# A change to a kernel

A Trainium2 kernel in Tile for eight cores. Each change is traced through the code before it is run; then its result is given, and at the end why.

## The inputs

From the reference program:

~~~python
kernel_name = 'mk_cond_seq_d2_seqx_r8_6b625c'
~~~

The reference program's inputs, by name, type and shape, before any split over the cores:

~~~text
x: bfloat16 [16, 128, 144]
cond_1152: bfloat16 [16, 144]
L0_cond_Wq: bfloat16 [144, 144]
L0_cond_Wk: bfloat16 [144, 144]
L0_cond_Wv: bfloat16 [144, 144]
L0_cond_Wp: bfloat16 [144, 144]
L0_cond_bp: bfloat16 [144]
L0_cond_W1: bfloat16 [144, 576]
L0_cond_b1: bfloat16 [576]
L0_cond_W2: bfloat16 [576, 144]
L0_cond_b2: bfloat16 [144]
L0_cond_Wa: bfloat16 [144, 864]
L0_cond_ba: bfloat16 [864]
L1_cond_W_qkv: bfloat16 [144, 432]
L1_cond_b_qkv: bfloat16 [432]
L1_cond_W_proj: bfloat16 [144, 144]
L1_cond_b_proj: bfloat16 [144]
L1_cond_W_fc1: bfloat16 [144, 576]
L1_cond_b_fc1: bfloat16 [576]
L1_cond_W_fc2: bfloat16 [576, 144]
L1_cond_b_fc2: bfloat16 [144]
L1_cond_W_ada: bfloat16 [144, 864]
L1_cond_b_ada: bfloat16 [864]
~~~

## The kernel

This version passes the check below.

~~~python
import numpy as np
import ml_dtypes
from concourse import mybir, bass
AF = mybir.ActivationFunctionType
ALU = mybir.AluOpType
AX = mybir.AxisListType
BF = mybir.dt.bfloat16
F32 = mybir.dt.float32
NEG = -1.0e30
def input_shard_spec():
    return {"x": (("core_a", "core_b", "hbm"), None, None),
            "cond_1152": (("core_a", "core_b", "hbm"), None)}
def _consts():
    a = np.zeros((128, 128 * 7), np.float32)
    p = np.arange(128)
    a[p, p] = 1.0
    for i in range(4):
        a[p % 32 == i, 128 * (1 + i):128 * (2 + i)] = -1.0
    q, k = np.meshgrid(p, p, indexing="ij")
    a[:, 640:768] = np.where(k > q, NEG, 0.0)
    a[:, 768:896] = np.where(q > k, NEG, 0.0)
    return a.astype(ml_dtypes.bfloat16)
def kernel(tc, ins, outs):
    nc = tc.nc
    V, S, G, T = nc.vector, nc.scalar, nc.gpsimd, nc.tensor
    out = outs[0]
    with tc.sbuf_pool(name="sb", bufs=1) as sb, \
         tc.psum_pool(name="pr", bufs=1) as pr, tc.psum_pool(name="ps", bufs=6) as ps:
        def st(name, shape, dt=BF):
            return sb.tile(shape, dt, name=name)
        def bank(shape, dt=F32):
            return ps.tile(shape, dt, name="bank", tag="bank")
        cst = nc.inline_tensor(_consts(), "cst")
        x = st("x", [128, 2, 144])
        cT = st("cT", [72, 2, 2])
        C = st("C", [128, 896])
        W = [dict() for _ in range(2)]
        nm = [dict(a="L0_cond_Wa", ba="L0_cond_ba", p="L0_cond_Wp", bp="L0_cond_bp", f1="L0_cond_W1", bf1="L0_cond_b1",
                   f2="L0_cond_W2", bf2="L0_cond_b2"),
              dict(a="L1_cond_W_ada", ba="L1_cond_b_ada", p="L1_cond_W_proj", bp="L1_cond_b_proj", f1="L1_cond_W_fc1",
                   bf1="L1_cond_b_fc1", f2="L1_cond_W_fc2", bf2="L1_cond_b_fc2")]
        for l in range(2):
            W[l]["a"] = st(f"wa{l}", [73, 2, 864])
            W[l]["qkv"] = st(f"wqkv{l}", [73, 2, 432])
            W[l]["p"] = st(f"wp{l}", [73, 2, 144])
            W[l]["f1"] = st(f"wf1{l}", [73, 2, 576])
            W[l]["f2"] = st(f"wf2{l}", [128, 4, 144])
            W[l]["f2t"] = st(f"wf2t{l}", [65, 144])
        def ck(ap):
            return ap.rearrange("(p k) n -> p k n", k=2)
        def row(ap):
            return ap.rearrange("(o n) -> o n", o=1)
        t0 = S.preload_act_table(AF.Exp)
        nc.sync.dma_start(out=cT[:], in_=ins["cond_1152"][:, :].rearrange("b (p k) -> p b k", k=2))
        S.dma_start(out=x[:], in_=ins["x"][:, :, :].rearrange("b t c -> t b c"))
        G.dma_start(out=C[:], in_=cst[:, :])
        nc.sync.dma_start(out=W[0]["a"][0:72], in_=ck(ins["L0_cond_Wa"][:, :]))
        S.dma_start(out=W[0]["a"][72:73, 0, :], in_=row(ins["L0_cond_ba"][:]))
        for i, n in enumerate(("Wq", "Wk", "Wv")):
            nc.sync.dma_start(out=W[0]["qkv"][0:72, :, 144 * i:144 * (i + 1)], in_=ck(ins["L0_cond_" + n][:, :]))
        nc.sync.dma_start(out=W[0]["p"][0:72], in_=ck(ins["L0_cond_Wp"][:, :]))
        def late_loads(l, qkv):
            n = nm[l]
            if qkv:
                nc.sync.dma_start(out=W[l]["a"][0:72], in_=ck(ins[n["a"]][:, :]))
                nc.sync.dma_start(out=W[l]["a"][72:73, 0, :], in_=row(ins[n["ba"]][:]))
                nc.sync.dma_start(out=W[l]["qkv"][0:72], in_=ck(ins["L1_cond_W_qkv"][:, :]))
                nc.sync.dma_start(out=W[l]["qkv"][72:73, 0, :], in_=row(ins["L1_cond_b_qkv"][:]))
                nc.sync.dma_start(out=W[l]["p"][0:72], in_=ck(ins[n["p"]][:, :]))
            nc.sync.dma_start(out=W[l]["p"][72:73, 0, :], in_=row(ins[n["bp"]][:]))
            nc.sync.dma_start(out=W[l]["f1"][0:72, :, 0:576], in_=ck(ins[n["f1"]][:, :]))
            nc.sync.dma_start(out=W[l]["f1"][72:73, 0, 0:576], in_=row(ins[n["bf1"]][:]))
            nc.sync.dma_start(out=W[l]["f2"][:], in_=ins[n["f2"]][0:512, :].rearrange("(k p) n -> p k n", p=128))
            nc.sync.dma_start(out=W[l]["f2t"][0:64], in_=ins[n["f2"]][512:576, :])
            nc.sync.dma_start(out=W[l]["f2t"][64:65], in_=row(ins[n["bf2"]][:]))
        late_loads(0, False)
        late_loads(1, True)
        zz = st("zz", [128, 512])
        V.memset(zz[:], 0.0)
        dm = pr.tile([128, 512], F32, name="dm")
        def warm(n, lhs=None, rhs=None):
            for _ in range(n):
                r = zz[:] if rhs is None else rhs
                T.matmul(dm[:, 0:r.shape[-1]], lhsT=zz[:, 0:128] if lhs is None else lhs, rhs=r, start=True, stop=True,
                         skip_group_check=True)
        sT = st("sT", [73, 2, 2])
        V.memset(sT[64:73], 1.0)
        nhalf = st("nhalf", [128, 1], F32)
        V.memset(nhalf[:], -0.5)
        warm(7)
        sB = [st(f"sB{b}", [73, 2, 128]) for b in range(2)]
        hT, ctxT, Vt, mp, aTt = {}, {}, {}, {}, {}
        qp, kp = [None, None], [None, None]
        for l in range(2):
            qp[l] = st(f"qp{l}", [73, 2, 8, 32])
            kp[l] = st(f"kp{l}", [73, 2, 2, 8, 32])
            for b in range(2):
                for i in range(2):
                    hT[l, i, b] = st(f"hT{l}{i}{b}", [73, 2, 128])
                ctxT[l, b] = st(f"ctxT{l}{b}", [73, 2, 128])
                Vt[l, b] = st(f"V{l}{b}", [128, 16, 10])
                mp[l, b] = st(f"mp{l}{b}", [128, 128])
                aTt[l, b] = st(f"aTt{l}{b}", [65, 128])
        def memsets(l):
            E = V if l == 0 else G
            E.memset(kp[l][:], 0.0)
            E.memset(qp[l][:], 0.0)
            for b in range(2):
                G.memset(hT[l, 0, b][64:73, 0, :], 1.0)
            for b in range(2):
                G.memset(Vt[l, b][:, :, 9:10], 1.0)
                G.memset(mp[l, b][:], 0.0)
            for b in range(2):
                G.memset(ctxT[l, b][64:73, 0, :], 1.0)
                G.memset(hT[l, 1, b][64:73, 0, :], 1.0)
                G.memset(aTt[l, b][64:65, :], 1.0)
        memsets(0)
        ident = C[:, 0:128]
        e = st("ec", [72, 2, 2], F32)
        S.activation(e[:], cT[:], AF.Exp, scale=-1.0)
        V.tensor_scalar(e[:], e[:], 1.0, None, ALU.add)
        V.reciprocal(e[:], e[:])
        V.tensor_tensor(sT[0:72].rearrange("p k b -> p b k"), e[:], cT[:], ALU.mult)
        mods = {}
        Wg = {}
        def setup(l, i):
            wa = W[l]["a"]
            pm = bank([72, 2, 2, 2])
            for a, kind in enumerate((3 * i, 3 * i + 1)):
                for ch in range(2):
                    o = wa[:, :, kind * 144:kind * 144 + 144].rearrange("p k (n c) -> p k c n", c=2)
                    T.matmul(pm[:, a, ch, :], lhsT=o[0:73, 0, ch], rhs=sT[0:73, 0, :], start=True, stop=False)
                    T.matmul(pm[:, a, ch, :], lhsT=o[0:72, 1, ch], rhs=sT[0:72, 1, :], start=False, stop=True)
            m = st(f"mods{l}{i}", [72, 2, 2, 2], F32)
            V.tensor_copy(m[:, 0:1], pm[:, 0:1])
            V.tensor_scalar(m[:, 1:2], pm[:, 1:2], 1.0, None, ALU.add)
            mods[l, i] = m
        def setup_pad(l):
            r = 72 if l == 0 else 73
            w = W[l]["qkv"]
            kv = w[:, :, 144:288].rearrange("p k (g v c) -> p k g v c", g=8, v=2)
            if l == 0:
                V.tensor_copy(qp[l][0:72, :, :, 0:18], w[0:72, :, 0:144].rearrange("p k (g c) -> p k g c", g=8))
                for v in range(2):
                    V.tensor_copy(kp[l][0:72, :, v, :, 9 * v:9 * v + 9], kv[0:72, :, :, v])
                return
            for ch in range(2):
                r = 73 - ch
                G.tensor_copy(qp[l][0:r, ch, :, 0:18], w[0:r, ch, 0:144].rearrange("p (g c) -> p g c", g=8))
                for v in range(2):
                    G.tensor_copy(kp[l][0:r, ch, v, :, 9 * v:9 * v + 9], kv[0:r, ch, :, v])
        def setup_g(l):
            wa = W[l]["a"]
            if l == 0:
                for b in range(2):
                    G.tensor_copy(sB[b][:], sT[:, :, b:b + 1].to_broadcast([73, 2, 128]))
            wa0 = wa[0:73, 0, :].rearrange("p (s k n) -> p s k n", s=2, k=3)[:, :, 2, :]
            wa1 = wa[0:72, 1, :].rearrange("p (s k n) -> p s k n", s=2, k=3)[:, :, 2, :]
            for b in range(2):
                pg = bank([128, 2, 144])
                T.matmul(pg[:], lhsT=sB[b][0:73, 0, :], rhs=wa0, start=True, stop=False)
                T.matmul(pg[:], lhsT=sB[b][0:72, 1, :], rhs=wa1, start=False, stop=True)
                g = st(f"g{l}{b}", [128, 2, 144])
                S.copy(g[:], pg[:])
                wp = st(f"wpg{l}{b}", [73, 2, 144])
                for ch in range(2):
                    r = 73 if ch == 0 else 72
                    G.tensor_tensor(wp[0:r, ch], W[l]["p"][0:r, ch], g[0:r, 0], ALU.mult)
                w2 = st(f"w2g{l}{b}", [128, 4, 144])
                for kk in range(4):
                    G.tensor_tensor(w2[:, kk], W[l]["f2"][:, kk], g[:, 1], ALU.mult)
                w2t = st(f"w2tg{l}{b}", [65, 144])
                G.tensor_tensor(w2t[:], W[l]["f2t"][:], g[0:65, 1], ALU.mult)
                Wg[l, b] = (wp, w2, w2t)
        xr = []
        xrt = pr.tile([128, 2, 144], F32, name="xr")
        for b in range(2):
            xr.append(xrt[:, b, :])
        def ln(l, i, b, src):
            stt = st(f"bs{l}{i}{b}", [128, 6], F32)
            ag = st(f"ag{l}{i}{b}", [128, 2], F32)
            rs = st(f"rs{l}{i}{b}", [128, 1], F32)
            xn = st(f"xn{l}{i}{b}", [128, 144])
            V.bn_stats(stt[:], src)
            V.bn_aggr(ag[:], stt[:])
            G.tensor_scalar(rs[:], ag[:, 1:2], 1e-6, None, ALU.add)
            G.tensor_tensor(rs[:], rs[:], nhalf[:], ALU.pow)
            V.tensor_scalar(xn[:], src, ag[:, 0:1], rs[:], ALU.subtract, ALU.mult)
            pt = bank([72, 2, 128], BF)
            xc = xn[:].rearrange("p (n c) -> p c n", c=2)
            for ch in range(2):
                T.transpose(pt[:, ch, :], xc[:, ch], ident)
            h = hT[l, i, b]
            m = mods[l, i]
            V.tensor_scalar(h[0:72, 0, :], pt[:, 0, :], m[:, 1, 0, b:b + 1], m[:, 0, 0, b:b + 1], ALU.mult, ALU.add)
            S.activation(h[0:72, 1, :], pt[:, 1, :], AF.Identity, scale=m[:, 1, 1, b:b + 1], bias=m[:, 0, 1, b:b + 1])
            return h
        QT, KT = {}, {}
        def qkv(l, b, h):
            r0 = 72 if l == 0 else 73
            qv = qp[l][:].rearrange("p k (g m) c -> p k g (m c)", g=2)
            kv = kp[l][:].rearrange("p k v (g m) c -> p k v g (m c)", g=2)
            qt = st(f"qt{l}{b}", [128, 2, 128])
            kt = st(f"kt{l}{b}", [128, 2, 2, 128])
            pq = bank([128, 2, 128])
            for g in range(2):
                T.matmul(pq[:, g, :], lhsT=qv[0:r0, 0, g], rhs=h[0:r0, 0, :], start=True, stop=False)
                T.matmul(pq[:, g, :], lhsT=qv[0:72, 1, g], rhs=h[0:72, 1, :], start=False, stop=True)
            S.copy(qt[:], pq[:])
            for v in range(2):
                pk = bank([128, 2, 128])
                for g in range(2):
                    T.matmul(pk[:, g, :], lhsT=kv[0:r0, 0, v, g], rhs=h[0:r0, 0, :], start=True, stop=False)
                    T.matmul(pk[:, g, :], lhsT=kv[0:72, 1, v, g], rhs=h[0:72, 1, :], start=False, stop=True)
                (V.tensor_copy if v == 0 else S.copy)(kt[:, v], pk[:])
            QT[l, b], KT[l, b] = qt, kt
        def vproj(l, b, h):
            r0 = 72 if l == 0 else 73
            pv = bank([128, 16, 9])
            T.matmul(pv[:], lhsT=h[0:r0, 0, :], rhs=W[l]["qkv"][0:r0, 0, 288:432], start=True, stop=False)
            T.matmul(pv[:], lhsT=h[0:72, 1, :], rhs=W[l]["qkv"][0:72, 1, 288:432], start=False, stop=True)
            S.copy(Vt[l, b][:, :, 0:9], pv[:])
        def scores(l, b):
            qt, kt = QT[l, b], KT[l, b]
            m = mp[l, b]
            mk = C[:, 640:768].rearrange("p (o k) -> p o k", o=1).to_broadcast([128, 4, 128])
            banks = [bank([128, 4, 128]) for _ in range(4)]
            if l == 0:
                for j in range(4):
                    T.matmul(banks[j][:], lhsT=ident, rhs=mk, start=True, stop=False, skip_group_check=True)
            for i in range(4):
                g, v = i // 2, i % 2
                for j in range(4):
                    p0 = 32 * j
                    T.matmul(banks[j][:, i, :], lhsT=qt[p0:p0 + 18, g, :], rhs=kt[p0:p0 + 18, v, g, :],
                             start=l == 1, stop=True, skip_group_check=True)
            for j in range(4):
                V.tensor_reduce(m[:, 32 * j:32 * j + 4], banks[j][:], axis=AX.X, op=ALU.max)
        PT = {}
        def probs(l, b):
            qt, kt = QT[l, b], KT[l, b]
            mT = st(f"mT{l}{b}", [128, 128])
            for hf in range(2):
                p0 = 64 * hf
                pm = bank([128, 128], BF)
                T.transpose(pm[p0:p0 + 64, :], mp[l, b][:, p0:p0 + 64], ident)
                S.copy(mT[p0:p0 + 64, :], pm[p0:p0 + 64, :])
            pT = st(f"pT{l}{b}", [128, 4, 4, 128])
            mk = C[:, 768:896].rearrange("p (o k) -> p o k", o=1).to_broadcast([128, 4, 128])
            banks = [bank([128, 4, 128]) for _ in range(4)]
            for hf in range(2):
                js = (2 * hf, 2 * hf + 1)
                if l == 0:
                    for j in js:
                        T.matmul(banks[j][:], lhsT=ident, rhs=mk, start=True, stop=False, skip_group_check=True)
                for i in range(4):
                    g, v = i // 2, i % 2
                    for j in js:
                        p0 = 32 * j
                        T.matmul(banks[j][:, i, :], lhsT=kt[p0:p0 + 18, v, g, :], rhs=qt[p0:p0 + 18, g, :],
                                 start=l == 1 and i == 0, stop=False, skip_group_check=True)
                for i in range(4):
                    for j in js:
                        p0 = 32 * j
                        T.matmul(banks[j][:, i, :], lhsT=C[p0:p0 + 4, 128 * (1 + i):128 * (2 + i)], rhs=mT[p0:p0 + 4, :],
                                 start=False, stop=True, skip_group_check=True)
                for j in js:
                    with tc.issue_after(tables[-1].ins):
                        last["exp"] = S.activation(pT[:, j], banks[j][:], AF.Exp, scale=1.0 / 3.0)
            PT[l, b] = pT
        def attn_out(l, b):
            pT = PT[l, b]
            po = bank([128, 16, 10])
            for j in range(4):
                for i in range(4):
                    g, v = i // 2, i % 2
                    hd = g * 8 + j * 2 + v
                    T.matmul(po[:, hd, :], lhsT=pT[:, j, i, :], rhs=Vt[l, b][:, hd, :], start=True, stop=True)
            rc = st(f"rc{l}{b}", [128, 16, 1], F32)
            V.reciprocal(rc[:], po[:, :, 9:10])
            cx = st(f"cx{l}{b}", [128, 16, 9])
            V.tensor_tensor(cx[:], po[:, :, 0:9], rc[:].to_broadcast([128, 16, 9]), ALU.mult)
            pt = bank([72, 2, 128], BF)
            cxf = cx[:].rearrange("p h d -> p (h d)").rearrange("p (n c) -> p c n", c=2)
            for ch in range(2):
                T.transpose(pt[:, ch, :], cxf[:, ch], ident)
            V.tensor_copy(ctxT[l, b][0:72], pt[:])
            wp = Wg[l, b][0]
            T.matmul(xr[b], lhsT=ctxT[l, b][0:73, 0, :], rhs=wp[0:73, 0, :], start=False, stop=False, skip_group_check=True)
            T.matmul(xr[b], lhsT=ctxT[l, b][0:72, 1, :], rhs=wp[0:72, 1, :], start=False, stop=True, skip_group_check=True)
        def mlp(l, b, h):
            fn = AF.Silu if l == 0 else AF.Gelu_apprx_tanh
            w1 = W[l]["f1"]
            p1 = bank([128, 4, 128])
            p2 = bank([64, 128])
            aT = st(f"aT{l}{b}", [128, 4, 128])
            for c in (4, 0, 1, 2, 3):
                o = p1[:, c, :] if c < 4 else p2[:]
                n = 128 if c < 4 else 64
                T.matmul(o, lhsT=w1[0:73, 0, 128 * c:128 * c + n], rhs=h[0:73, 0, :], start=True, stop=False)
                T.matmul(o, lhsT=w1[0:72, 1, 128 * c:128 * c + n], rhs=h[0:72, 1, :], start=False, stop=True)
            with tc.issue_after(tables[-1].ins):
                S.activation(aTt[l, b][0:64, :], p2[:], fn)
                last["act"] = S.activation(aT[:], p1[:], fn)
            _, w2, w2t = Wg[l, b]
            for c in range(4):
                T.matmul(xr[b], lhsT=aT[:, c, :], rhs=w2[:, c, :], start=False, stop=False, skip_group_check=True)
            T.matmul(xr[b], lhsT=aTt[l, b][:], rhs=w2t[:], start=False, stop=True, skip_group_check=True)
        last = {}
        tables = []
        def table(fn, key):
            with tc.issue_after(last[key].ins):
                tables.append(S.preload_act_table(fn))
        tables.append(t0)
        setup(0, 0)
        setup_pad(0)
        T.matmul(xrt[:], lhsT=ident, rhs=x[:], start=True, stop=True, skip_group_check=True)
        for l in range(2):
            hs = [ln(l, 0, b, x[:, b, :] if l == 0 else xr[b]) for b in range(2)]
            for b in range(2):
                qkv(l, b, hs[b])
                scores(l, b)
            for b in range(2):
                vproj(l, b, hs[b])
                probs(l, b)
            table(AF.Silu if l == 0 else AF.Gelu_apprx_tanh, "exp")
            if l == 0:
                setup_g(0)
                setup(0, 1)
                memsets(1)
                setup_pad(1)
            for b in range(2):
                attn_out(l, b)
            hs = [ln(l, 1, b, xr[b]) for b in range(2)]
            if l == 0:
                setup(1, 0)
            for b in range(2):
                mlp(l, b, hs[b])
            if l == 0:
                table(AF.Exp, "act")
                setup_g(1)
                setup(1, 1)
        mine = [st(f"mine{b}", [128, 144]) for b in range(2)]
        every = [st(f"every{b}", [128, 8, 144]) for b in range(2)]
        for b in range(2):
            (V.tensor_copy if b == 0 else S.copy)(mine[b][:], xr[b])
        with tc.collective(replica_groups=[list(range(8))], shared_outs=[e[:] for e in every], sems=2) as cc:
            for b in range(2):
                cc.remote_dma_broadcast_einops(every[b][:], mine[b][:], remote_sem=cc.sems[b], repeat="R p f -> S p R f")
            for b in range(2):
                cc.wait_inc(cc.sems[b], 16, acquire=[every[b][:]])
        ov = out[:, :, :].rearrange("(r b) t c -> b t r c", b=2)
        nc.sync.dma_start(out=ov[0], in_=every[0][:])
        nc.scalar.dma_start(out=ov[1], in_=every[1][:])
~~~

## The check

Each version is built for the chip and then run in the instruction-level simulator with its race detector on. The run must end, and the outputs must be finite and agree with the reference within bounds. A version can fail by a data race, a semaphore race, a deadlock, NaN or inf, wrong values, a read of memory that it has not written, or a refusal by the build. The simulator fills memory that was never written with NaN and refuses most reads of bytes that still belong to an earlier tile. Tile gives a tile its slot at its first write; tiles of one tag take their slots in the order in which the code first writes them, while other ready work may be reordered; a deadlock over slots is found when the kernel is built.

## Change 1, to the kernel above

~~~diff
--- before.py
+++ after.py
@@ -50,7 +50,7 @@
             return ap.rearrange("(p k) n -> p k n", k=2)
         def row(ap):
             return ap.rearrange("(o n) -> o n", o=1)
-        t0 = S.preload_act_table(AF.Exp)
+        S.preload_act_table(AF.Exp)
         nc.sync.dma_start(out=cT[:], in_=ins["cond_1152"][:, :].rearrange("b (p k) -> p b k", k=2))
         S.dma_start(out=x[:], in_=ins["x"][:, :, :].rearrange("b t c -> t b c"))
         G.dma_start(out=C[:], in_=cst[:, :])
@@ -77,17 +77,14 @@
         late_loads(1, True)
         zz = st("zz", [128, 512])
         V.memset(zz[:], 0.0)
-        dm = pr.tile([128, 512], F32, name="dm")
-        def warm(n, lhs=None, rhs=None):
+        def warm(n, cols=512):
+            t = bank([128, 512])
             for _ in range(n):
-                r = zz[:] if rhs is None else rhs
-                T.matmul(dm[:, 0:r.shape[-1]], lhsT=zz[:, 0:128] if lhs is None else lhs, rhs=r, start=True, stop=True,
-                         skip_group_check=True)
+                T.matmul(t[:, 0:cols], lhsT=zz[:, 0:128], rhs=zz[:, 0:cols], start=True, stop=True, skip_group_check=True)
         sT = st("sT", [73, 2, 2])
         V.memset(sT[64:73], 1.0)
         nhalf = st("nhalf", [128, 1], F32)
         V.memset(nhalf[:], -0.5)
-        warm(7)
         sB = [st(f"sB{b}", [73, 2, 128]) for b in range(2)]
         hT, ctxT, Vt, mp, aTt = {}, {}, {}, {}, {}
         qp, kp = [None, None], [None, None]
@@ -101,29 +98,31 @@
                 Vt[l, b] = st(f"V{l}{b}", [128, 16, 10])
                 mp[l, b] = st(f"mp{l}{b}", [128, 128])
                 aTt[l, b] = st(f"aTt{l}{b}", [65, 128])
-        def memsets(l):
+        def memsets(l, part):
             E = V if l == 0 else G
-            E.memset(kp[l][:], 0.0)
-            E.memset(qp[l][:], 0.0)
+            if part == 0:
+                E.memset(kp[l][:], 0.0)
+                E.memset(qp[l][:], 0.0)
+                return
             for b in range(2):
-                G.memset(hT[l, 0, b][64:73, 0, :], 1.0)
-            for b in range(2):
-                G.memset(Vt[l, b][:, :, 9:10], 1.0)
-                G.memset(mp[l, b][:], 0.0)
-            for b in range(2):
-                G.memset(ctxT[l, b][64:73, 0, :], 1.0)
-                G.memset(hT[l, 1, b][64:73, 0, :], 1.0)
-                G.memset(aTt[l, b][64:65, :], 1.0)
-        memsets(0)
+                E.memset(hT[l, 0, b][64:73, 0, :], 1.0)
+                E.memset(Vt[l, b][:, :, 9:10], 1.0)
+                E.memset(mp[l, b][:], 0.0)
+                E.memset(ctxT[l, b][64:73, 0, :], 1.0)
+                E.memset(hT[l, 1, b][64:73, 0, :], 1.0)
+                E.memset(aTt[l, b][64:65, :], 1.0)
         ident = C[:, 0:128]
-        e = st("ec", [72, 2, 2], F32)
-        S.activation(e[:], cT[:], AF.Exp, scale=-1.0)
-        V.tensor_scalar(e[:], e[:], 1.0, None, ALU.add)
-        V.reciprocal(e[:], e[:])
-        V.tensor_tensor(sT[0:72].rearrange("p k b -> p b k"), e[:], cT[:], ALU.mult)
-        mods = {}
-        Wg = {}
-        def setup(l, i):
+        mods, Wg, gt, xr = {}, {}, {}, []
+        for b in range(2):
+            t = pr.tile([128, 144], F32, name=f"xr{b}")
+            xr.append(t)
+        def silu_c():
+            e = st("ec", [72, 2, 2], F32)
+            S.activation(e[:], cT[:], AF.Exp, scale=-1.0)
+            V.tensor_scalar(e[:], e[:], 1.0, None, ALU.add)
+            V.reciprocal(e[:], e[:])
+            V.tensor_tensor(sT[0:72].rearrange("p k b -> p b k"), e[:], cT[:], ALU.mult)
+        def setup_mm(l, i):
             wa = W[l]["a"]
             pm = bank([72, 2, 2, 2])
             for a, kind in enumerate((3 * i, 3 * i + 1)):
@@ -132,218 +131,337 @@
                     T.matmul(pm[:, a, ch, :], lhsT=o[0:73, 0, ch], rhs=sT[0:73, 0, :], start=True, stop=False)
                     T.matmul(pm[:, a, ch, :], lhsT=o[0:72, 1, ch], rhs=sT[0:72, 1, :], start=False, stop=True)
             m = st(f"mods{l}{i}", [72, 2, 2, 2], F32)
-            V.tensor_copy(m[:, 0:1], pm[:, 0:1])
-            V.tensor_scalar(m[:, 1:2], pm[:, 1:2], 1.0, None, ALU.add)
             mods[l, i] = m
-        def setup_pad(l):
-            r = 72 if l == 0 else 73
+            return pm, m
+        def setup(l, i, fast=False):
+            pm, m = setup_mm(l, i)
+            if fast:
+                V.tensor_copy(m[:, 0:1], pm[:, 0:1])
+                V.tensor_scalar(m[:, 1:2], pm[:, 1:2], 1.0, None, ALU.add)
+            else:
+                S.copy(m[:], pm[:])
+                G.tensor_scalar(m[:, 1:2], m[:, 1:2], 1.0, None, ALU.add)
+        def pad_q(l):
+            E, r = (V, 72) if l == 0 else (G, 73)
             w = W[l]["qkv"]
-            kv = w[:, :, 144:288].rearrange("p k (g v c) -> p k g v c", g=8, v=2)
             if l == 0:
                 V.tensor_copy(qp[l][0:72, :, :, 0:18], w[0:72, :, 0:144].rearrange("p k (g c) -> p k g c", g=8))
-                for v in range(2):
-                    V.tensor_copy(kp[l][0:72, :, v, :, 9 * v:9 * v + 9], kv[0:72, :, :, v])
                 return
             for ch in range(2):
                 r = 73 - ch
                 G.tensor_copy(qp[l][0:r, ch, :, 0:18], w[0:r, ch, 0:144].rearrange("p (g c) -> p g c", g=8))
-                for v in range(2):
+        def pad_k(l):
+            kv = W[l]["qkv"][:, :, 144:288].rearrange("p k (g v c) -> p k g v c", g=8, v=2)
+            for v in range(2):
+                if l == 0:
+                    V.tensor_copy(kp[l][0:72, :, v, :, 9 * v:9 * v + 9], kv[0:72, :, :, v])
+                    continue
+                for ch in range(2):
+                    r = 73 - ch
                     G.tensor_copy(kp[l][0:r, ch, v, :, 9 * v:9 * v + 9], kv[0:r, ch, :, v])
-        def setup_g(l):
+        def make_sB():
+            for b in range(2):
+                G.tensor_copy(sB[b][:], sT[:, :, b:b + 1].to_broadcast([73, 2, 128]))
+        def gates(l, b):
             wa = W[l]["a"]
-            if l == 0:
-                for b in range(2):
-                    G.tensor_copy(sB[b][:], sT[:, :, b:b + 1].to_broadcast([73, 2, 128]))
             wa0 = wa[0:73, 0, :].rearrange("p (s k n) -> p s k n", s=2, k=3)[:, :, 2, :]
             wa1 = wa[0:72, 1, :].rearrange("p (s k n) -> p s k n", s=2, k=3)[:, :, 2, :]
-            for b in range(2):
-                pg = bank([128, 2, 144])
-                T.matmul(pg[:], lhsT=sB[b][0:73, 0, :], rhs=wa0, start=True, stop=False)
-                T.matmul(pg[:], lhsT=sB[b][0:72, 1, :], rhs=wa1, start=False, stop=True)
-                g = st(f"g{l}{b}", [128, 2, 144])
-                S.copy(g[:], pg[:])
-                wp = st(f"wpg{l}{b}", [73, 2, 144])
-                for ch in range(2):
-                    r = 73 if ch == 0 else 72
-                    G.tensor_tensor(wp[0:r, ch], W[l]["p"][0:r, ch], g[0:r, 0], ALU.mult)
-                w2 = st(f"w2g{l}{b}", [128, 4, 144])
-                for kk in range(4):
-                    G.tensor_tensor(w2[:, kk], W[l]["f2"][:, kk], g[:, 1], ALU.mult)
-                w2t = st(f"w2tg{l}{b}", [65, 144])
-                G.tensor_tensor(w2t[:], W[l]["f2t"][:], g[0:65, 1], ALU.mult)
-                Wg[l, b] = (wp, w2, w2t)
-        xr = []
-        xrt = pr.tile([128, 2, 144], F32, name="xr")
-        for b in range(2):
-            xr.append(xrt[:, b, :])
-        def ln(l, i, b, src):
+            pg = bank([128, 2, 144])
+            T.matmul(pg[:], lhsT=sB[b][0:73, 0, :], rhs=wa0, start=True, stop=False)
+            T.matmul(pg[:], lhsT=sB[b][0:72, 1, :], rhs=wa1, start=False, stop=True)
+            gt[l, b] = st(f"g{l}{b}", [128, 2, 144])
+            S.copy(gt[l, b][:], pg[:])
+        def fold_p(l, b):
+            g = gt[l, b]
+            wp = st(f"wpg{l}{b}", [73, 2, 144])
+            for ch in range(2):
+                r = 73 - ch
+                G.tensor_tensor(wp[0:r, ch], W[l]["p"][0:r, ch], g[0:r, 0], ALU.mult)
+            Wg[l, b, 0] = wp
+        def fold_2(l, b):
+            g = gt[l, b]
+            w2 = st(f"w2g{l}{b}", [128, 4, 144])
+            for kk in range(4):
+                G.tensor_tensor(w2[:, kk], W[l]["f2"][:, kk], g[:, 1], ALU.mult)
+            w2t = st(f"w2tg{l}{b}", [65, 144])
+            G.tensor_tensor(w2t[:], W[l]["f2t"][:], g[0:65, 1], ALU.mult)
+            Wg[l, b, 1] = (w2, w2t)
+        lnt, QT, KT, PT, SB, TB, MTt, po, cxt, pf, aT = ({} for _ in range(11))
+        def ln_a(l, i, b):
+            src = x[:, b, :] if (l, i) == (0, 0) else xr[b][:]
             stt = st(f"bs{l}{i}{b}", [128, 6], F32)
             ag = st(f"ag{l}{i}{b}", [128, 2], F32)
+            ve = st(f"ve{l}{i}{b}", [128, 1], F32)
             rs = st(f"rs{l}{i}{b}", [128, 1], F32)
-            xn = st(f"xn{l}{i}{b}", [128, 144])
             V.bn_stats(stt[:], src)
             V.bn_aggr(ag[:], stt[:])
-            G.tensor_scalar(rs[:], ag[:, 1:2], 1e-6, None, ALU.add)
-            G.tensor_tensor(rs[:], rs[:], nhalf[:], ALU.pow)
+            V.tensor_scalar(ve[:], ag[:, 1:2], 1e-6, None, ALU.add)
+            G.tensor_tensor(rs[:], ve[:], nhalf[:], ALU.pow)
+            lnt[l, i, b] = (src, ag, rs)
+        def ln_x(l, i, b):
+            src, ag, rs = lnt[l, i, b]
+            xn = st(f"xn{l}{i}{b}", [128, 144])
             V.tensor_scalar(xn[:], src, ag[:, 0:1], rs[:], ALU.subtract, ALU.mult)
-            pt = bank([72, 2, 128], BF)
-            xc = xn[:].rearrange("p (n c) -> p c n", c=2)
+            lnt[l, i, b] = xn
+        def ln_t(l, i, b):
+            xc = lnt[l, i, b][:].rearrange("p (n c) -> p c n", c=2)
+            pts = []
             for ch in range(2):
-                T.transpose(pt[:, ch, :], xc[:, ch], ident)
+                pt = bank([72, 128], BF)
+                T.transpose(pt[:], xc[:, ch], ident)
+                pts.append(pt)
+            lnt[l, i, b] = pts
+        def ln_e(l, i, b):
             h = hT[l, i, b]
             m = mods[l, i]
-            V.tensor_scalar(h[0:72, 0, :], pt[:, 0, :], m[:, 1, 0, b:b + 1], m[:, 0, 0, b:b + 1], ALU.mult, ALU.add)
-            S.activation(h[0:72, 1, :], pt[:, 1, :], AF.Identity, scale=m[:, 1, 1, b:b + 1], bias=m[:, 0, 1, b:b + 1])
-            return h
-        QT, KT = {}, {}
-        def qkv(l, b, h):
+            pt = lnt[l, i, b]
+            V.tensor_scalar(h[0:72, 0, :], pt[0][:], m[:, 1, 0, b:b + 1], m[:, 0, 0, b:b + 1], ALU.mult, ALU.add)
+            S.activation(h[0:72, 1, :], pt[1][:], AF.Identity, scale=m[:, 1, 1, b:b + 1], bias=m[:, 0, 1, b:b + 1])
+        def q_(l, b):
+            h = hT[l, 0, b]
             r0 = 72 if l == 0 else 73
-            qv = qp[l][:].rearrange("p k (g m) c -> p k g (m c)", g=2)
-            kv = kp[l][:].rearrange("p k v (g m) c -> p k v g (m c)", g=2)
-            qt = st(f"qt{l}{b}", [128, 2, 128])
-            kt = st(f"kt{l}{b}", [128, 2, 2, 128])
+            w = qp[l][:].rearrange("p k (g m) c -> p k g (m c)", g=2)
+            QT[l, b] = st(f"qt{l}{b}", [128, 2, 128])
+            KT[l, b] = [st(f"kt{l}{b}{v}", [128, 2, 128]) for v in range(2)]
             pq = bank([128, 2, 128])
             for g in range(2):
-                T.matmul(pq[:, g, :], lhsT=qv[0:r0, 0, g], rhs=h[0:r0, 0, :], start=True, stop=False)
-                T.matmul(pq[:, g, :], lhsT=qv[0:72, 1, g], rhs=h[0:72, 1, :], start=False, stop=True)
-            S.copy(qt[:], pq[:])
-            for v in range(2):
-                pk = bank([128, 2, 128])
-                for g in range(2):
-                    T.matmul(pk[:, g, :], lhsT=kv[0:r0, 0, v, g], rhs=h[0:r0, 0, :], start=True, stop=False)
-                    T.matmul(pk[:, g, :], lhsT=kv[0:72, 1, v, g], rhs=h[0:72, 1, :], start=False, stop=True)
-                (V.tensor_copy if v == 0 else S.copy)(kt[:, v], pk[:])
-            QT[l, b], KT[l, b] = qt, kt
-        def vproj(l, b, h):
+                T.matmul(pq[:, g, :], lhsT=w[0:r0, 0, g], rhs=h[0:r0, 0, :], start=True, stop=False)
+                T.matmul(pq[:, g, :], lhsT=w[0:72, 1, g], rhs=h[0:72, 1, :], start=False, stop=True)
+            S.copy(QT[l, b][:], pq[:])
+        def k_(l, b, v, cp):
+            h = hT[l, 0, b]
+            r0 = 72 if l == 0 else 73
+            w = kp[l][:].rearrange("p k v (g m) c -> p k v g (m c)", g=2)
+            pk = bank([128, 2, 128])
+            for g in range(2):
+                T.matmul(pk[:, g, :], lhsT=w[0:r0, 0, v, g], rhs=h[0:r0, 0, :], start=True, stop=False)
+                T.matmul(pk[:, g, :], lhsT=w[0:72, 1, v, g], rhs=h[0:72, 1, :], start=False, stop=True)
+            cp(KT[l, b][v][:], pk[:])
+        def v_(l, b):
+            h = hT[l, 0, b]
             r0 = 72 if l == 0 else 73
             pv = bank([128, 16, 9])
             T.matmul(pv[:], lhsT=h[0:r0, 0, :], rhs=W[l]["qkv"][0:r0, 0, 288:432], start=True, stop=False)
             T.matmul(pv[:], lhsT=h[0:72, 1, :], rhs=W[l]["qkv"][0:72, 1, 288:432], start=False, stop=True)
             S.copy(Vt[l, b][:, :, 0:9], pv[:])
-        def scores(l, b):
+        mkS = C[:, 640:768].rearrange("p (o k) -> p o k", o=1).to_broadcast([128, 4, 128])
+        mkT = C[:, 768:896].rearrange("p (o k) -> p o k", o=1).to_broadcast([128, 4, 128])
+        def smask(l, b, hf):
+            SB[l, b, hf] = [bank([128, 4, 128]) for _ in range(2)]
+            if l == 0:
+                for t in SB[l, b, hf]:
+                    T.matmul(t[:], lhsT=ident, rhs=mkS, start=True, stop=False, skip_group_check=True)
+        def s_(l, b, hf):
             qt, kt = QT[l, b], KT[l, b]
-            m = mp[l, b]
-            mk = C[:, 640:768].rearrange("p (o k) -> p o k", o=1).to_broadcast([128, 4, 128])
-            banks = [bank([128, 4, 128]) for _ in range(4)]
-            if l == 0:
-                for j in range(4):
-                    T.matmul(banks[j][:], lhsT=ident, rhs=mk, start=True, stop=False, skip_group_check=True)
             for i in range(4):
                 g, v = i // 2, i % 2
-                for j in range(4):
-                    p0 = 32 * j
-                    T.matmul(banks[j][:, i, :], lhsT=qt[p0:p0 + 18, g, :], rhs=kt[p0:p0 + 18, v, g, :],
-                             start=l == 1, stop=True, skip_group_check=True)
-            for j in range(4):
-                V.tensor_reduce(m[:, 32 * j:32 * j + 4], banks[j][:], axis=AX.X, op=ALU.max)
-        PT = {}
-        def probs(l, b):
-            qt, kt = QT[l, b], KT[l, b]
-            mT = st(f"mT{l}{b}", [128, 128])
-            for hf in range(2):
-                p0 = 64 * hf
-                pm = bank([128, 128], BF)
-                T.transpose(pm[p0:p0 + 64, :], mp[l, b][:, p0:p0 + 64], ident)
-                S.copy(mT[p0:p0 + 64, :], pm[p0:p0 + 64, :])
-            pT = st(f"pT{l}{b}", [128, 4, 4, 128])
-            mk = C[:, 768:896].rearrange("p (o k) -> p o k", o=1).to_broadcast([128, 4, 128])
-            banks = [bank([128, 4, 128]) for _ in range(4)]
-            for hf in range(2):
-                js = (2 * hf, 2 * hf + 1)
-                if l == 0:
-                    for j in js:
-                        T.matmul(banks[j][:], lhsT=ident, rhs=mk, start=True, stop=False, skip_group_check=True)
+                for jj in range(2):
+                    p0 = 64 * hf + 32 * jj
+                    T.matmul(SB[l, b, hf][jj][:, i, :], lhsT=qt[p0:p0 + 18, g, :], rhs=kt[v][p0:p0 + 18, g, :],
+                             start=l == 1 and i == 0, stop=True, skip_group_check=True)
+        def mx(l, b, j):
+            V.tensor_reduce(mp[l, b][:, 32 * j:32 * j + 4], SB[l, b, j // 2][j % 2][:], axis=AX.X, op=ALU.max)
+        def mt(l, b, hf, cp):
+            if hf == 0:
+                MTt[l, b] = [st(f"mT{l}{b}{k}", [128, 128]) for k in range(2)]
+            p0 = 64 * hf
+            pm = bank([128, 128], BF)
+            T.transpose(pm[p0:p0 + 64, :], mp[l, b][:, p0:p0 + 64], ident)
+            cp(MTt[l, b][hf][p0:p0 + 64, :], pm[p0:p0 + 64, :])
+        def tmask(l, b, hf):
+            TB[l, b, hf] = [bank([128, 4, 128]) for _ in range(2)]
+            if hf == 0:
+                PT[l, b] = [st(f"pT{l}{b}{j}", [128, 4, 128]) for j in range(4)]
+            if l == 0:
+                for t in TB[l, b, hf]:
+                    T.matmul(t[:], lhsT=ident, rhs=mkT, start=True, stop=False, skip_group_check=True)
+        def t_(l, b, hf):
+            qt, kt, mT = QT[l, b], KT[l, b], MTt[l, b][hf]
+            for i in range(4):
+                g, v = i // 2, i % 2
+                for jj in range(2):
+                    p0 = 64 * hf + 32 * jj
+                    T.matmul(TB[l, b, hf][jj][:, i, :], lhsT=kt[v][p0:p0 + 18, g, :], rhs=qt[p0:p0 + 18, g, :],
+                             start=l == 1 and i == 0, stop=False, skip_group_check=True)
+            for i in range(4):
+                for jj in range(2):
+                    p0 = 64 * hf + 32 * jj
+                    T.matmul(TB[l, b, hf][jj][:, i, :], lhsT=C[p0:p0 + 4, 128 * (1 + i):128 * (2 + i)], rhs=mT[p0:p0 + 4, :],
+                             start=False, stop=True, skip_group_check=True)
+        def ex(l, b, j):
+            S.activation(PT[l, b][j][:], TB[l, b, j // 2][j % 2][:], AF.Exp, scale=1.0 / 3.0)
+        def av(l, b, hf):
+            if hf == 0:
+                po[l, b] = bank([128, 16, 10])
+            for j in (2 * hf, 2 * hf + 1):
                 for i in range(4):
-                    g, v = i // 2, i % 2
-                    for j in js:
-                        p0 = 32 * j
-                        T.matmul(banks[j][:, i, :], lhsT=kt[p0:p0 + 18, v, g, :], rhs=qt[p0:p0 + 18, g, :],
-                                 start=l == 1 and i == 0, stop=False, skip_group_check=True)
-                for i in range(4):
-                    for j in js:
-                        p0 = 32 * j
-                        T.matmul(banks[j][:, i, :], lhsT=C[p0:p0 + 4, 128 * (1 + i):128 * (2 + i)], rhs=mT[p0:p0 + 4, :],
-                                 start=False, stop=True, skip_group_check=True)
-                for j in js:
-                    with tc.issue_after(tables[-1].ins):
-                        last["exp"] = S.activation(pT[:, j], banks[j][:], AF.Exp, scale=1.0 / 3.0)
-            PT[l, b] = pT
-        def attn_out(l, b):
-            pT = PT[l, b]
-            po = bank([128, 16, 10])
-            for j in range(4):
-                for i in range(4):
-                    g, v = i // 2, i % 2
-                    hd = g * 8 + j * 2 + v
-                    T.matmul(po[:, hd, :], lhsT=pT[:, j, i, :], rhs=Vt[l, b][:, hd, :], start=True, stop=True)
+                    hd = (i // 2) * 8 + j * 2 + i % 2
+                    T.matmul(po[l, b][:, hd, :], lhsT=PT[l, b][j][:, i, :], rhs=Vt[l, b][:, hd, :], start=True, stop=True)
+        def rec(l, b):
             rc = st(f"rc{l}{b}", [128, 16, 1], F32)
-            V.reciprocal(rc[:], po[:, :, 9:10])
+            V.reciprocal(rc[:], po[l, b][:, :, 9:10])
+            cxt[l, b] = rc
+        def mul(l, b):
             cx = st(f"cx{l}{b}", [128, 16, 9])
-            V.tensor_tensor(cx[:], po[:, :, 0:9], rc[:].to_broadcast([128, 16, 9]), ALU.mult)
+            V.tensor_tensor(cx[:], po[l, b][:, :, 0:9], cxt[l, b][:].to_broadcast([128, 16, 9]), ALU.mult)
             pt = bank([72, 2, 128], BF)
             cxf = cx[:].rearrange("p h d -> p (h d)").rearrange("p (n c) -> p c n", c=2)
             for ch in range(2):
                 T.transpose(pt[:, ch, :], cxf[:, ch], ident)
-            V.tensor_copy(ctxT[l, b][0:72], pt[:])
-            wp = Wg[l, b][0]
-            T.matmul(xr[b], lhsT=ctxT[l, b][0:73, 0, :], rhs=wp[0:73, 0, :], start=False, stop=False, skip_group_check=True)
-            T.matmul(xr[b], lhsT=ctxT[l, b][0:72, 1, :], rhs=wp[0:72, 1, :], start=False, stop=True, skip_group_check=True)
-        def mlp(l, b, h):
+            cxt[l, b] = pt
+        def proj(l, b):
+            V.tensor_copy(ctxT[l, b][0:72], cxt[l, b][:])
+            wp = Wg[l, b, 0]
+            T.matmul(xr[b][:], lhsT=ctxT[l, b][0:73, 0, :], rhs=wp[0:73, 0, :], start=False, stop=False, skip_group_check=True)
+            T.matmul(xr[b][:], lhsT=ctxT[l, b][0:72, 1, :], rhs=wp[0:72, 1, :], start=False, stop=True, skip_group_check=True)
+        def f1(l, b):
             fn = AF.Silu if l == 0 else AF.Gelu_apprx_tanh
             w1 = W[l]["f1"]
-            p1 = bank([128, 4, 128])
-            p2 = bank([64, 128])
-            aT = st(f"aT{l}{b}", [128, 4, 128])
-            for c in (4, 0, 1, 2, 3):
-                o = p1[:, c, :] if c < 4 else p2[:]
-                n = 128 if c < 4 else 64
-                T.matmul(o, lhsT=w1[0:73, 0, 128 * c:128 * c + n], rhs=h[0:73, 0, :], start=True, stop=False)
-                T.matmul(o, lhsT=w1[0:72, 1, 128 * c:128 * c + n], rhs=h[0:72, 1, :], start=False, stop=True)
-            with tc.issue_after(tables[-1].ins):
-                S.activation(aTt[l, b][0:64, :], p2[:], fn)
-                last["act"] = S.activation(aT[:], p1[:], fn)
-            _, w2, w2t = Wg[l, b]
+            h = hT[l, 1, b]
+            aT[l, b] = [st(f"aT{l}{b}{k}", [128, 2, 128]) for k in range(2)]
+            for k in range(3):
+                p = bank([128, 2, 128]) if k < 2 else bank([64, 1, 128])
+                n = 128 if k < 2 else 64
+                for c in range(2 if k < 2 else 1):
+                    c0 = 256 * k + 128 * c
+                    T.matmul(p[:, c, :], lhsT=w1[0:73, 0, c0:c0 + n], rhs=h[0:73, 0, :], start=True, stop=False)
+                    T.matmul(p[:, c, :], lhsT=w1[0:72, 1, c0:c0 + n], rhs=h[0:72, 1, :], start=False, stop=True)
+                S.activation(aT[l, b][k][:] if k < 2 else aTt[l, b][0:64, :], p[:] if k < 2 else p[:, 0, :], fn)
+        def f2(l, b):
+            w2, w2t = Wg[l, b, 1]
             for c in range(4):
-                T.matmul(xr[b], lhsT=aT[:, c, :], rhs=w2[:, c, :], start=False, stop=False, skip_group_check=True)
-            T.matmul(xr[b], lhsT=aTt[l, b][:], rhs=w2t[:], start=False, stop=True, skip_group_check=True)
-        last = {}
-        tables = []
-        def table(fn, key):
-            with tc.issue_after(last[key].ins):
-                tables.append(S.preload_act_table(fn))
-        tables.append(t0)
-        setup(0, 0)
-        setup_pad(0)
-        T.matmul(xrt[:], lhsT=ident, rhs=x[:], start=True, stop=True, skip_group_check=True)
-        for l in range(2):
-            hs = [ln(l, 0, b, x[:, b, :] if l == 0 else xr[b]) for b in range(2)]
-            for b in range(2):
-                qkv(l, b, hs[b])
-                scores(l, b)
-            for b in range(2):
-                vproj(l, b, hs[b])
-                probs(l, b)
-            table(AF.Silu if l == 0 else AF.Gelu_apprx_tanh, "exp")
-            if l == 0:
-                setup_g(0)
-                setup(0, 1)
-                memsets(1)
-                setup_pad(1)
-            for b in range(2):
-                attn_out(l, b)
-            hs = [ln(l, 1, b, xr[b]) for b in range(2)]
-            if l == 0:
-                setup(1, 0)
-            for b in range(2):
-                mlp(l, b, hs[b])
-            if l == 0:
-                table(AF.Exp, "act")
-                setup_g(1)
-                setup(1, 1)
+                T.matmul(xr[b][:], lhsT=aT[l, b][c // 2][:, c % 2, :], rhs=w2[:, c, :], start=False, stop=False,
+                         skip_group_check=True)
+            T.matmul(xr[b][:], lhsT=aTt[l, b][:], rhs=w2t[:], start=False, stop=True, skip_group_check=True)
+        def x0(b):
+            T.matmul(xr[b][:], lhsT=ident, rhs=x[:, b, :], start=True, stop=True, skip_group_check=True)
+        A, B = 0, 1
+        va, sa = V.tensor_copy, S.copy
+        ET = mybir.EngineType
+        with tc.manual_schedule(engines={ET.PE, ET.DVE, ET.Activation, ET.Pool}):
+            memsets(0, 1)
+            memsets(1, 0)
+            warm(7)
+            silu_c()
+            ln_a(0, 0, A)
+            ln_a(0, 0, B)
+            setup(0, 0, True)
+            ln_x(0, 0, A)
+            pad_q(0)
+            ln_x(0, 0, B)
+            pad_k(0)
+            ln_t(0, 0, A)
+            ln_t(0, 0, B)
+            ln_e(0, 0, A)
+            ln_e(0, 0, B)
+            make_sB()
+            x0(A)
+            x0(B)
+            for l in range(2):
+                q_(l, A)
+                k_(l, A, 0, va)
+                k_(l, A, 1, sa)
+                if l == 0:
+                    q_(l, B)
+                    k_(l, B, 0, va)
+                    k_(l, B, 1, sa)
+                else:
+                    ln_x(1, 0, B)
+                    ln_t(1, 0, B)
+                smask(l, A, 0)
+                s_(l, A, 0)
+                mx(l, A, 0)
+                if l == 1:
+                    ln_e(1, 0, B)
+                mx(l, A, 1)
+                smask(l, A, 1)
+                s_(l, A, 1)
+                if l == 1:
+                    q_(l, B)
+                    k_(l, B, 0, va)
+                    k_(l, B, 1, sa)
+                mx(l, A, 2)
+                mx(l, A, 3)
+                gates(l, A)
+                gates(l, B)
+                fold_p(l, A)
+                fold_p(l, B)
+                fold_2(l, A)
+                fold_2(l, B)
+                setup(l, 1)
+                v_(l, A)
+                v_(l, B)
+                if l == 0:
+                    memsets(1, 1)
+                    pad_q(1)
+                    pad_k(1)
+                mt(l, A, 0, sa)
+                tmask(l, A, 0)
+                t_(l, A, 0)
+                ex(l, A, 0)
+                smask(l, B, 0)
+                s_(l, B, 0)
+                mx(l, B, 0)
+                mx(l, B, 1)
+                mt(l, A, 1, sa)
+                ex(l, A, 1)
+                tmask(l, A, 1)
+                t_(l, A, 1)
+                smask(l, B, 1)
+                s_(l, B, 1)
+                mx(l, B, 2)
+                mx(l, B, 3)
+                ex(l, A, 2)
+                av(l, A, 0)
+                mt(l, B, 0, sa)
+                tmask(l, B, 0)
+                t_(l, B, 0)
+                ex(l, A, 3)
+                ex(l, B, 0)
+                av(l, A, 1)
+                rec(l, A)
+                mt(l, B, 1, va)
+                ex(l, B, 1)
+                tmask(l, B, 1)
+                t_(l, B, 1)
+                mul(l, A)
+                ex(l, B, 2)
+                av(l, B, 0)
+                ex(l, B, 3)
+                S.preload_act_table(AF.Silu if l == 0 else AF.Gelu_apprx_tanh)
+                proj(l, A)
+                ln_a(l, 1, A)
+                av(l, B, 1)
+                rec(l, B)
+                mul(l, B)
+                ln_x(l, 1, A)
+                ln_t(l, 1, A)
+                proj(l, B)
+                ln_e(l, 1, A)
+                ln_a(l, 1, B)
+                f1(l, A)
+                ln_x(l, 1, B)
+                ln_t(l, 1, B)
+                if l == 0:
+                    setup(1, 0)
+                f2(l, A)
+                if l == 0:
+                    ln_a(1, 0, A)
+                ln_e(l, 1, B)
+                f1(l, B)
+                if l == 0:
+                    S.preload_act_table(AF.Exp)
+                    ln_x(1, 0, A)
+                    ln_t(1, 0, A)
+                    f2(l, B)
+                    ln_e(1, 0, A)
+                    ln_a(1, 0, B)
+                else:
+                    f2(l, B)
         mine = [st(f"mine{b}", [128, 144]) for b in range(2)]
         every = [st(f"every{b}", [128, 8, 144]) for b in range(2)]
         for b in range(2):
-            (V.tensor_copy if b == 0 else S.copy)(mine[b][:], xr[b])
+            (V.tensor_copy if b == 0 else S.copy)(mine[b][:], xr[b][:])
         with tc.collective(replica_groups=[list(range(8))], shared_outs=[e[:] for e in every], sems=2) as cc:
             for b in range(2):
                 cc.remote_dma_broadcast_einops(every[b][:], mine[b][:], remote_sem=cc.sems[b], repeat="R p f -> S p R f")
~~~

### Trace

1. The diff, hunk by hunk.
- The Exp preload no longer returns `t0`.
- `dm` leaves pool `pr`; `warm` now writes a `bank`-tag tile.
- `memsets(l)` becomes `memsets(l, part)`, and the direct call `memsets(0)` goes.
- `xrt` becomes two tiles, `xr0` and `xr1`. The SiLU code moves into `silu_c`. `setup` gains a ScalarE/GpSimd path, and the padding is split into `pad_q` and `pad_k`.
- The gates, LN, q, k, v, scores, probs and MLP code is split into small functions. `kt`, `mT`, `pT` and `aT` are split into several tiles.
- `issue_after`, `table`, `last` and `tables` go. A `tc.manual_schedule` block over PE, DVE, Activation and Pool lists every step.
- The tail reads `xr[b][:]`.

2. PSUM space. Before: `dm`, `xr` and six `bank` slots, 8 banks. After: `xr0`, `xr1` and six slots, 8 banks. Each `xr` tile is 144 × 4 = 576 bytes, within one 2 KiB bank. It fits exactly.

3. Can the `bank` slots deadlock under a fixed order? Live tiles are counted in written order.
- `ln_t(0,0,A)` and `ln_t(0,0,B)` hold 2 + 2 = 4 until the two `ln_e`.
- Scores hold 2 per half. At l = 1, `ln_t(1,0,B)` adds 2, giving 4, and `ln_e(1,0,B)` frees them.
- Middle: after `tmask(l,A,1)` (2) and `smask(l,B,1)` (2) there are 4; `mx` 2 and 3 leave 2 and `ex(l,A,2)` leaves 1. `av(l,A,0)` makes 2, `mt(l,B,0)` briefly 3, `tmask(l,B,0)` 4.
- Later: after `ex(l,A,3)`, `ex(l,B,0)` and `ex(l,B,1)` only `po[A]` remains. `tmask(l,B,1)` makes 3, and `mul(l,A)` briefly 4.
- Last: `ln_t(1,0,A)` holds 2 with nothing else open.
The peak is 4 of 6. Every reader that frees a tile stands before the next need, so each engine can follow the written order to its end.

4. Accumulation flags. At l = 0 `smask` starts the whole bank with `start=True`, and `s_` then uses `start=l == 1 and i == 0`, false, so it adds. At l = 1 only i = 0 starts the bank. By the Trainium skill's PSUM page, `first_mm` clears the bits over the whole 2 KiB bank on the quadrants written, so i = 1, 2, 3 find clear bits and overwrite disjoint columns. Within one half, jj = 0 and jj = 1 are different row tiles but write different `SB` tiles, hence different banks. The sums are sound.

5. Residual bank. `x0(b)` uses `start=True` over 144 columns of `xr[b]`; `proj` and `f2` add with `start=False` on those columns. Each b now has its own bank, so one start cannot clear the other's bits. `ln_a(1,0,B)` is written after `f2(0,B)`, and `ln_a(1,0,A)` after `f2(0,A)`. Closed.

6. Python names before use. `lnt[1,0,B]` is filled by `ln_a(1,0,B)` at the end of trip l = 0, then used by `ln_x(1,0,B)` in trip l = 1. `mods[1,0]` comes from `setup(1, 0)` before `ln_e(1,0,A)`. `Wg[l,b,0]` and `Wg[l,b,1]` come from the folds before `proj` and `f2`. `make_sB` precedes `gates`. No name is missing.

7. Engine legality. The slow path of `setup` reads PSUM by `S.copy`; `G.tensor_scalar` then touches only SBUF `m`. The folds on GpSimd read `gt`, in SBUF. GpSimd has no operand in PSUM.

8. Who zeroes each padded tile? The function has two branches: `if part == 0:` does `E.memset(kp[l][:], 0.0)`, `E.memset(qp[l][:], 0.0)` and `return`; otherwise it sets `hT`, `Vt`, `mp`, `ctxT` and `aTt`. The calls in the schedule are `memsets(0, 1)`, `memsets(1, 0)` and, at l = 0, `memsets(1, 1)`. The removed `memsets(0)` did both parts for l = 0. Is (0, 0) called anywhere? None of the added lines does so, and no unchanged line calls `memsets`. So `kp[0]` and `qp[0]` receive no memset.

9. What else writes them? `pad_q(0)` writes `qp[0][0:72, :, :, 0:18]`: columns 18 to 31 of every 32-column group stay unwritten. `pad_k(0)` writes `kp[0][0:72, :, v, :, 9 * v:9 * v + 9]`: for v = 0 columns 0–8, for v = 1 columns 9–17; 23 of 32 columns stay unwritten in each.

10. Who reads them? `q_(0, A)` takes `w[0:r0, 0, g]` with `(m c)` merged, 4 × 32 = 128 columns, r0 = 72, as `lhsT`. That includes columns 18–31, never written. `k_(0, A, 0, va)` reads the 128 columns of `kp[0]` for v = 0, including 9–31.

11. Could the bad columns be harmless? For q, output rows 18–31 of each group of 32 are outside `qt[p0:p0 + 18]`. For k they are not: `s_` contracts `kt[v][p0:p0 + 18, g, :]`, where for v = 0 rows 9–17 come from unwritten weights. The zeros were what separated the two heads, so NaN fill would enter every score. The memory is single-buffered under its own names, so no earlier tile supplies zeros.

12. Forecast. Slots, flags and names hold. The missing `memsets(0, 0)` is certain on every schedule, and the first event is the PE read of never-written columns of `qp[0]` in `q_(0, A)`, followed by `kp[0]`. NaN would follow downstream, but the unwritten read is the cause and comes first. The version is expected to fail as a read of memory it never wrote, with NaN as the alternate label.

Verdict before the run: it reads memory that it has not written, or goes out of bounds (chance of passing: 3 in 100).

### Result

The version read memory that it had not written, or went out of bounds.

~~~text
concourse.bass_interp.WorkerFailure: Worker process crashed during simulation: 1 (exit code 1), 2 (exit code 1), 3 (exit code 1), 4 (exit code 1), 5 (exit code 1), 6 (exit code 1), 7 (exit code 1), 8 (exit code 1)
Worker 1 raised RuntimeError: Attempt to read data for sbuf tensor qp0_153 (id: 26) accessed memory that's partially uninitialized
(The other workers' errors are in this exception's `raised`, and on stderr.)
~~~

## Trying a fix

Step 8 of the trace already found this fault. The message's `qp0_153`, "partially uninitialized", is `qp[0]`: `pad_q(0)` fills 18 of every 32 columns, while `q_(0, A)` reads all. The missing `memsets(0, 0)` must precede both pads; it also zeroes `kp[0]`, the same slip.

~~~diff
--- before.py
+++ after.py
@@ -340,4 +340,5 @@
         ET = mybir.EngineType
         with tc.manual_schedule(engines={ET.PE, ET.DVE, ET.Activation, ET.Pool}):
+            memsets(0, 0)
             memsets(0, 1)
             memsets(1, 0)
~~~

`memsets(0, 0)` zeroes all of `kp[0]` and `qp[0]` on VectorE before `pad_q(0)` and `pad_k(0)` overwrite their columns on the same engine. No tile is added, so SBUF space and the peak of 4 among 6 `bank` slots are unchanged. The other padded tiles keep their memsets, and each producer stands before its reader. The remaining risk is a fault later in the long fixed schedule that the early read hid. Chance of passing: 88 in 100.

The patched version passed the check.

The pass confirms that `memsets(0, 0)` cures the fault: both padded tiles hold their zeros before the pads, and no second fault showed in the simulator; the patched version was not run on a chip. It gives up nothing of the change and keeps the fixed schedule. A direct call before the `tc.manual_schedule` block, where `memsets(0)` stood, would be another place for it (not run).

## Why change 1 failed

The rule that decides the case is the stated check's: a matmul's read, as `lhsT`, of SBUF that was never written is refused. Before the change, `memsets(0)` zeroed both padded tiles of layer 0 ahead of `setup_pad(0)`.

A chip would be harmed through `kp[0]`: leftover bytes in the unwritten columns would enter every layer-0 score. The stray rows of `qt` are skipped (not run).

The trace in hindsight. The forecast was right. Steps 8 to 10 decided it. One count in step 3 is one too high: in `mul(l, A)` the `tensor_tensor`, the last reader of `po[l, A]`, stands before the first transpose into `pt`, so 3 tiles are open there, not 4; the peak of 4 of 6 and the forecast do not change. The patched version keeps the lines of steps 3 to 5 and passed, which bears out the slot order, the accumulation flags and the residual banks for the simulator. Step 11's spread of bad values into the scores stays not run, because the read stops first.

To carry over. When one initialising function is split by a part argument, list every (layer, part) pair the old call covered and match each to a call in the new schedule, above all for padded tiles whose later writes cover only some columns.
